# A change to a kernel

A Trainium2 kernel in raw Bass. Each change is traced through the code before it is run; then its result is given, and at the end why.

## The inputs

From the reference program:

~~~python
kernel_name = 'mk_gnn_preln_d2_gnn_r8_8cc54d'
~~~

The reference program's inputs, by name, type and shape:

~~~text
x: float32 [12500, 64]
src: int32 [212500]
dst: int32 [212500]
edge_attr_64: float32 [212500, 64]
L0_gnn_W1: float32 [64, 128]
L0_gnn_b1: float32 [128]
L0_gnn_W2: float32 [128, 64]
L0_gnn_b2: float32 [64]
L0_gnn_bn_gamma: float32 [64]
L0_gnn_bn_beta: float32 [64]
L1_gnn_W1: float32 [64, 64]
L1_gnn_b1: float32 [64]
L1_gnn_W2: float32 [64, 64]
L1_gnn_b2: float32 [64]
L1_gnn_ln_w: float32 [1]
L1_gnn_ln_b: float32 [1]
~~~

## The kernel

This version passes the check below. Parts that the changes do not touch are left out, as marked.

~~~python
from contextlib import ExitStack
import concourse.bass as bass
from concourse import mybir
ALU = mybir.AluOpType
ACT = mybir.ActivationFunctionType
F32 = mybir.dt.float32
I32 = mybir.dt.int32
F16 = mybir.dt.float16
BF16 = mybir.dt.bfloat16
FP8 = mybir.dt.float8e4
U16 = mybir.dt.uint16
X = mybir.AxisListType.X
# ... lines 13 to 17 left out
PN = 125
W = 96
NT = 10
# ... lines 21 to 42 left out
MAGIC = 12582912.0
GW = 0.8
NCH = 4
JH = 4
# ... lines 47 to 49 left out
def make_plan(k, D, built, groups, with_gather, at0, J, reach):
# ... lines 51 to 53 left out
    pe, act, dve, sp, pool = [], [], [], [], []
    seq = []
    if k == 0:
        seq = [("built", w) for w in built]
    else:
        old = [w for w in range(D) if w not in built]
        n_b = 0
        for q in range(D):
            if n_b < len(built) and q >= 6 and (q - 5) * len(built) >= n_b * (D - 7):
                seq.append(("built", built[n_b]))
                n_b += 1
            else:
                seq.append(("loaded", old.pop(0)))
        assert not old and n_b == len(built)
    b = at0["b"]
    for q, (kind, w) in enumerate(seq):
# ... lines 70 to 112 left out
    for c in range(J // JH):
        lo, hi = c * JH * PN, (c + 1) * JH * PN
        last = 0
        for u, (due, kind, v) in enumerate(use):
            a, b = (seq[v][1] * PN, (seq[v][1] + 1) * PN) if kind == "win" else reach(groups[v])
# ... lines 118 to 152 left out
    if k == 1:
        for q in range(NCH):
            j0, j1 = q * J // NCH, (q + 1) * J // NCH
# ... lines 156 to 160 left out
        for c in range(J // JH):
# ... lines 162 to 166 left out
        sp = [(t, kind, v) for t, kind, v in sp if kind != "fetch" or v >= 3]
# ... lines 168 to 172 left out
    pe, act, dve, sp = ([(kind, v) for _, kind, v in sorted(e)] for e in (pe, act, dve, sp))
    gats = [n for n, g in enumerate(groups) if g in with_gather]
    return dict(D=D, seq=seq, built=built, groups=groups, gats=gats, gat_of={n: i for i, n in enumerate(gats)},
                use=[(kind, v) for _, kind, v in use], turn=turn, pe=pe, act=act, dve=dve, sp=sp, done=done, early=cutpos, **at0)
def kernel_body(nc, x, src, dst, edge, W01, b01, W02, b02, gamma, beta,
                          W11, b11, W12, b12, ln_w, ln_b, src_turned, dst_turned, ends, row_first, group_first, out):
    E = src.shape[0]
    J = x.shape[1] // F
    N = J * PN
    G = E // (P * NT)
    R = (E - G * P * NT) // 2
    assert N == J * PN and 1 < R <= P and E == G * P * NT + 2 * R and (NSUB - 1) * SUB < PN <= NSUB * SUB == P
    NG = G + 1
    JF = J * F
    JC = J // NCH
    assert J % NCH == 0 and J % 2 == 0 and J % AP_STEP == 0 and J // AP_STEP == NAP
    D0, D1 = DENSE[0], DENSE[1]
    assert D1 == DENSE[2] and RED < D0 < D1
    QG = [(PN * d * (E // N) - MARGIN) // (P * NT) for d in DENSE]
    G0 = QG[0]
    KC = J * SUB // 2
# ... lines 194 to 201 left out
    pe, act, dve, pool, sp = nc.tensor, nc.scalar, nc.vector, nc.gpsimd, nc.sync
    engines = [pe, act, dve, pool, sp]
    with ExitStack() as ctx:
        def sb(name, shape, dt=F32):
            return ctx.enter_context(nc.sbuf_tensor(name, shape, dt))
        def sem(name):
            return ctx.enter_context(nc.semaphore(name))
        tables = [nc.dram_tensor(f"table{k}", [N, 3 * F], BF16, kind="Internal").ap() for k in range(3)]
        x1_dram = nc.dram_tensor("x1_dram", [N, F], F32, kind="Internal").ap()
        o_A = J * XC // 2
        n_A = J * P // 4
# ... lines 213 to 215 left out
        n_e = 3 * NT * FE
# ... lines 217 to 221 left out
        o_g = max(o_hb + 2 * JH * PN, o_e + JF)
        o_S = o_g + NSLOT * NT * 3 * F // 2
        o_v = o_S + NS * NT * W // 2
        o_q = o_v + 2 * F
        AR = o_q + 2 * FE
        n_st = JH * F * 2 + JH * 3 * F // 2
        assert 2 * n_st <= o_oh - o_e
        acc = sb("acc", [P, N + W])
        arena = sb("arena", [P, AR])
        X1 = arena[:, 0:JF]
        C = arena[:, o_A:o_A + JF]
        H = arena[:, o_A + JF:o_A + 2 * JF]
        assert 2 * JF == NA * n_A and JF <= o_A and 2 * J <= AR - o_v
        mean = arena[:, o_v:o_v + J]
        var = arena[:, o_v + J:o_v + 2 * J]
        w12a = arena[0:F, o_S:o_S + F]
        X1g = arena[:, o_e:o_e + JF]
        X1f = arena[:, o_A + 2 * n_A:o_A + 4 * n_A]
        assert 2 * D1 % NA == 2 and 2 * n_A == JF
        C2 = arena[:, o_e:o_e + JF]
        hbuf = [arena[:, o_hb + i * JH * PN:o_hb + (i + 1) * JH * PN] for i in range(2)]
# ... lines 243 to 249 stand in the diff
        modT = sb("modT", [P, NBLD], F16)
        lag = keyT[0:1, 0:2 * NG].bitcast(F32)
        oddT = sb("oddT", [P, NBLD], F16)
        iota1 = sb("iota1", [P, KC], F16)
        src_l = sb("src_l", [P, 2], I32)
        dst_l = sb("dst_l", [P, 2], I32)
        dstb_l = sb("dstb_l", [P, 1], I32)
        rel_l = sb("rel_l", [P, 5])
        relh_l = sb("relh_l", [P, 2], F16)
        base = sb("base", [1, NG], I32)
        rowid = sb("rowid", [P, 1], I32)
        rowf = sb("rowf", [P, 1])
        tile_p = sb("tile_p", [P, 2])
        ident = sb("ident", [P, P])
        identb = sb("identb", [P, P], BF16)
        ones = sb("ones", [P, P])
        w01 = sb("w01", [F, HID])
# ... lines 267 to 271 left out
        hst = sb("hst", [F, 2, J // JH])
        hneg = sb("hneg", [F, J // JH])
        bns = sb("bns", [F, 12])
        cst = sb("cst", [P, 2, J // JH])
        cneg = sb("cneg", [P, J // JH])
        lnwb = sb("lnwb", [P, 2])
        dis = sb("dis", [P, J])
        dis2 = sb("dis2", [P, J])
# ... lines 280 to 296 left out
        Xs = arena[:, 0:o_A].bitcast(BF16).rearrange("p (j x) -> p j x", x=XC)
        Xp = [Xs[:, :, i * F:(i + 1) * F] for i in range(3)]
        def part(o, k, n):
            return arena[:, o + k * n:o + (k + 1) * n]
# ... lines 301 to 308 left out
        def ebuf(k, i=0):
            return part(o_e + k * n_e, i, NT * FE)
        def e3(k):
            upper = part(o_e, k, n_e).bitcast(BF16)[:, 1:2 * n_e:2]
            return upper.rearrange("p (s t f) -> p t s f", s=3, t=NT)
        def gbuf(n):
            return part(o_g, n, NT * 3 * F // 2).bitcast(BF16).rearrange("p (t f) -> p t f", f=3 * F)
        def sbuf(n):
            return part(o_S, n, NT * W // 2).bitcast(BF16).rearrange("p (t w) -> p t w", w=W)
# ... lines 318 to 321 left out
        def node_x(i):
            return arena[:, o_e + i * n_st + 2 * JH * F:o_e + (i + 1) * n_st].bitcast(BF16).rearrange(
# ... lines 324 to 326 left out
        def qbuf(k):
            return part(o_q, k, FE)[0:W, :]
        order0 = []
        for n in range(max(G0, NG - G0)):
            order0 += [g for g in (G0 + n, n) if (g < NG if g >= G0 else n < G0) and (g != n or n < G0)]
        assert sorted(order0) == list(range(NG))
        l_src, l_dst, l_small, l_w, l_first = sem("l_src"), sem("l_dst"), sem("l_small"), sem("l_w"), sem("l_first")
        l_x = [sem(f"l_x{c}") for c in range(NCH)]
        l_xr = sem("l_xr")
        st_tab, st_x1, st_out = sem("st_tab"), sem("st_x1"), sem("st_out")
        k_iota, k_zero, v_seeds, l_spare = sem("k_iota"), sem("k_zero"), sem("v_seeds"), sem("l_spare")
        a_run, a_turn = sem("a_run"), sem("a_turn")
        m_mean, m_tiles, m_cen, m_sq, m_var, m_sd, m_rs, m_nrm, m_tnrm = (
            sem(n) for n in ("m_mean", "m_tiles", "m_cen", "m_sq", "m_var", "m_sd", "m_rs", "m_nrm", "m_tnrm"))
        v_ident, v_first, v_less, p_less = (sem(n) for n in ("v_ident", "v_first", "v_less", "p_less"))
        v_row, v_run, v_odd, v_mod, v_key = (sem(n) for n in ("v_row", "v_run", "v_odd", "v_mod", "v_key"))
        d_row = [sem(f"d_row{h}") for h in range(2)]
# ... lines 344 to 350 stand in the diff
        p_loop, a_loop = sem("p_loop"), sem("a_loop")
        v_set, a_dsq = sem("v_set"), sem("a_dsq")
        v_oh, p_bld, a_ev, p_app, v_fold = (sem(n) for n in ("v_oh", "p_bld", "a_ev", "p_app", "v_fold"))
        v_S, v_rest1, v_rest2, p_q, v_fq, p_win, v_add = (
            sem(n) for n in ("v_S", "v_rest1", "v_rest2", "p_q", "v_fq", "p_win", "v_add"))
        d_gat = [sem(f"d_gat{i}") for i in range(NSLOT)]
        d_edg = [sem(f"d_edg{i}") for i in range(NEDGE)]
        d_cnt = [sem(f"d_cnt{i}") for i in range(NA)]
        st_cnt = [sem(f"st_cnt{i}") for i in range(NA)]
        p_hid, a_hid, p_up, a_hout, a_hmean, a_hvar = (
            sem(n) for n in ("p_hid", "a_hid", "p_up", "a_hout", "a_hmean", "a_hvar"))
        p_sum, v_part = sem("p_sum"), sem("v_part")
        v_bvar, a_bsd, v_bn, a_aff, p_x1, a_sdeg, v_x1, v_w12 = (
            sem(n) for n in ("v_bvar", "a_bsd", "v_bn", "a_aff", "p_x1", "a_sdeg", "v_x1", "v_w12"))
        p_node, v_conv, a_nhi, p_self, a_scopy, v_nrest, a_nmid, v_nlo = (
            sem(n) for n in ("p_node", "v_conv", "a_nhi", "p_self", "a_scopy", "v_nrest", "a_nmid", "v_nlo"))
        st_node = [sem(f"st_node{i}") for i in range(2)]
# ... lines 368 to 383 stand in the diff
        edge_g = edge[0:G * P * NT, :].rearrange("(g p t) f -> g p t f", p=P, t=NT)
        edge_r = edge[G * P * NT:E, :].rearrange("(p t) f -> p t f", t=2)
        src_g = src[0:G * P * NT].rearrange("(g p t) -> g p t", p=P, t=NT)
        dst_g = dst[0:G * P * NT].rearrange("(g p t) -> g p t", p=P, t=NT)
        src_r = src[G * P * NT:E].rearrange("(p t) -> p t", t=2)
        dst_r = dst[G * P * NT:E].rearrange("(p t) -> p t", t=2)
        dst_row = dst[0:NROW * P].rearrange("(t e) -> t e", e=P)
        EG = P * NT
        NE = NC * P
        pairs = acc[:, 0:2 * NE].bitcast(I32)
        rows_i, fl = acc[:, 2 * NE:3 * NE].bitcast(I32), acc[:, 2 * NE:3 * NE]
        n_late = 3 * NE
        seed_w = acc[:, n_late:n_late + P].bitcast(I32)
        seed_k = acc[:, n_late + P:n_late + P + KC].bitcast(I32)
        assert n_late + P + KC <= N + W
        NG_ALL = NT * G
        dst_i = part(o_w, 0, NG_ALL).bitcast(I32)
        base_b = arena[:, o_w + NG_ALL:o_w + NG_ALL + NG].bitcast(I32)
# ... lines 402 to 413 left out
        iota = arena[:, o_r:o_r + P]
        run_f = arena[:, o_r + P:o_r + P + 4 * NC].rearrange("p (i c) -> p i c", c=NC)
        run_i = arena[:, o_r + P + 4 * NC:o_r + P + 5 * NC].bitcast(I32)
        run_b = arena[:, o_r + P + 5 * NC:o_r + P + 6 * NC].bitcast(I32)
        o_f = o_r + P + 6 * NC
        first_f = arena[:, o_f:o_f + 3 * NRB].rearrange("p (i c) -> p i c", c=NRB)
        run_first = arena[:, o_f + 3 * NRB:o_f + 4 * NRB].bitcast(I32)
        o_n = o_f + 4 * NRB
        less_m, scale_b = (arena[0:PN, o_n + i * J:o_n + (i + 1) * J] for i in range(2))
        assert o_n + 2 * J <= o_v
# ... lines 424 to 440 left out
        acc_j = acc[:, 0:N].rearrange("f (j p) -> f j p", p=PN)
        chunk = [(c * JC, (c + 1) * JC) for c in range(NCH)]
        def sp_load():
# ... lines 444 to 447 left out
            sp.dma_start(src_l[0:R, :], src_r).then_inc(l_small, 16)
            sp.dma_start(dst_l[0:R, :], dst_r).then_inc(l_small, 16)
            sp.dma_start(dstb_l[0:R, :], dst[G * EG:G * EG + 1].rearrange("(a b) -> a b", a=1).broadcast_to(
                [R, 1])).then_inc(l_small, 16)
            sp.dma_start(srcT[:, :, :], src_turned[:, :, G0:G]).then_inc(l_src, 16)
# ... lines 453 to 464 left out
            sp.dma_start(arena[PN:P, o_A:o_A + n], spare).then_inc(l_spare, 16)
        LN_ORDER = (3, 2, 0, 1)
        def act_load():
            for c in LN_ORDER:
                j0, j1 = chunk[c]
                for p0, p1 in bands():
                    act.dma_start(X1[p0:p1, j0 * F:j1 * F], x[p0:p1, j0 * F:j1 * F]).then_inc(l_x[c], 16)
# ... lines 472 to 491 left out
        def dve_late_constants():
# ... lines 493 to 498 left out
            less_p = float(NSUB * SUB - PN)
            V(dve.tensor_scalar(tile_p[:, 0:1], rowf[:, 0:1], float(NSUB), less_p, ALU.is_ge, ALU.mult))
            for i in range(2, P // NSUB):
                V(dve.tensor_scalar(tile_p[:, 1:2], rowf[:, 0:1], float(i * NSUB), less_p, ALU.is_ge, ALU.mult))
                V(dve.tensor_tensor(tile_p[:, 0:1], tile_p[:, 0:1], tile_p[:, 1:2], ALU.add))
            V(dve.tensor_scalar(bound, bound, tile_p[:, 0:1], None, ALU.subtract))
            V(dve.tensor_scalar(late, bound, float(D0 * PN), None, ALU.is_ge))
            V(dve.scalar_tensor_tensor(out=bound, in0=late, scalar=-float(RED * PN), in1=bound,
                                       op0=ALU.mult, op1=ALU.add))
            V(dve.tensor_scalar(limit, late, float((QG[1] - QG[0]) * EG), float(QG[0] * EG), ALU.mult, ALU.add))
        def dve_first_rows():
# ... lines 510 to 513 left out
            V(dve.tensor_scalar(tile, tile, MAGIC, None, ALU.add))
            V(dve.tensor_scalar(tile, tile, MAGIC, None, ALU.subtract))
            V(dve.scalar_tensor_tensor(out=node, in0=tile, scalar=-float(PN), in1=node, op0=ALU.mult, op1=ALU.add))
            V(dve.tensor_scalar(four, node, 1.0 / SUB, 0.5 / SUB - 0.5, ALU.mult, ALU.add))
            V(dve.tensor_scalar(four, four, MAGIC, None, ALU.add))
            V(dve.tensor_scalar(four, four, MAGIC, None, ALU.subtract))
            V(dve.scalar_tensor_tensor(out=node, in0=tile, scalar=float(NSUB), in1=four, op0=ALU.mult, op1=ALU.add))
# ... lines 521 to 547 left out
        def dve_runs(h):
# ... lines 549 to 554 left out
            V(dve.scalar_tensor_tensor(out=row, in0=row, scalar=float(P), in1=more, op0=ALU.mult, op1=ALU.add))
            dve.tensor_copy(run_b[:, c0:c1], row).then_inc(v_run, 1)
        def dve_limits():
            limit = run_f[:, 2, :]
            V(dve.tensor_tensor(limit, limit, run_f[:, 1, :], ALU.subtract))
# ... lines 560 to 574 left out
        def act_zero():
            act.wait_ge(v_seeds, 1)
            act.copy(acc[:, n_late:N + W], zero.broadcast_to([P, N + W - n_late])).then_inc(k_zero, 1)
# ... lines 578 to 581 left out
        def dve_keys(h):
# ... lines 583 to 588 left out
            V(dve.tensor_tensor(by_run(rel), dst_e, per_run(bound, c0, c1), ALU.subtract))
# ... lines 590 to 597 left out
            V(dve.tensor_scalar(flo, flo, MAGIC, None, ALU.add))
            V(dve.tensor_scalar(flo, flo, MAGIC, None, ALU.subtract))
            dve.scalar_tensor_tensor(out=mod, in0=flo, scalar=-float(PN), in1=sf, op0=ALU.mult, op1=ALU.add).then_inc(
# ... lines 601 to 627 left out
        def dve_lists():
            dve.wait_ge(l_dst, 2 * 16)
            firsts = base_b[:, 0:G].rearrange("p (a g) -> p a g", a=1).broadcast_to([P, NT, G])
            dve.tensor_tensor(relT[:, :, :], dst_i.rearrange("p (t g) -> p t g", g=G), firsts, ALU.subtract).then_inc(
                v_list, 1)
            dve.wait_ge(l_small, N_SMALL)
            V(dve.tensor_copy(rel_l[0:R, 0:2], dst_l[0:R, :]))
            V(dve.tensor_copy(rel_l[0:R, 4:5], dstb_l[0:R, :]))
            V(dve.tensor_scalar(rel_l[0:R, 2:4], rel_l[0:R, 0:2], rel_l[0:R, 4:5], None, ALU.subtract))
            dve.tensor_copy(relh_l[0:R, :], rel_l[0:R, 2:4]).then_inc(v_list, 1)
        def dve_check_lists():
# ... lines 639 to 642 left out
            V(dve.tensor_copy(mm[0:R, 12:14], rel_l[0:R, 2:4]))
            V(dve.tensor_reduce(mm[:, 14:15], mm[:, 0:14], X, ALU.max))
            V(dve.tensor_reduce(mm[:, 15:16], mm[:, 0:14], X, ALU.min))
            V(dve.tensor_scalar(mm[:, 0:1], mm[:, 14:15], float(W - 1), None, ALU.is_gt))
# ... lines 647 to 653 left out
            V(dve.tensor_scalar(mm[0:1, 0:1], mm[0:1, 0:1], float(LAG - 1) - STRIDE, None, ALU.is_gt))
            V(dve.tensor_scalar(mm[0:1, 1:2], mm[0:1, 1:2], float(1 - LAG) - STRIDE, None, ALU.is_lt))
# ... lines 656 to 676 left out
        def dve_first_center(c):
            j0, j1 = chunk[c]
            dve.tensor_tensor(v3(H, j0, j1), v3(X1, j0, j1), bc_f(mean, j0, j1), ALU.subtract).then_inc(m_cen, 1)
        def act_first_square(c):
            j0, j1 = chunk[c]
            act.wait_ge(m_cen, c + 1)
            act.activation(C[0:PN, j0 * F:j1 * F], H[0:PN, j0 * F:j1 * F], ACT.Square).then_inc(m_sq, 1)
# ... lines 684 to 687 left out
        def act_first_deviation():
            act.wait_ge(m_var, 2)
            act.wait_ge(m_tiles, 2)
            act.activation(var[0:PN, 0:J], var[0:PN, 0:J], ACT.Sqrt, bias=epst[0:PN, 0:1], scale=1.0 / F).then_inc(
                m_sd, 1)
        def dve_first_scale():
            dve.wait_ge(m_sd, 1)
            V(dve.reciprocal(var[0:PN, 0:J], var[0:PN, 0:J]))
            dve.tensor_tensor(scale_b[:, 0:J], less_m[:, 0:J], var[0:PN, 0:J], ALU.mult).then_inc(m_rs, 1)
            for c in range(2):
                j0, j1 = chunk[c]
                dve.scalar_tensor_tensor(out=v3(H, j0, j1), in0=v3(H, j0, j1), scalar=0.0, in1=bc_f(var, j0, j1),
                                         op0=ALU.max, op1=ALU.mult).then_inc(m_nrm, 1)
        def act_scale_tiles(c):
            j0, j1 = chunk[c]
            act.wait_ge(m_rs, 1)
            for j in range(j0, j1):
                last = act.activation(H[0:PN, j * F:(j + 1) * F], X1[0:PN, j * F:(j + 1) * F], ACT.Relu,
# ... lines 706 to 708 left out
        def act_hi(k, c):
            j0, j1 = chunk[c]
            act.copy(Xp[0][0:PN, j0:j1, :], v3(H, j0, j1)).then_inc(a_hi, 1)
        def quarters_to(k, c):
            return k * NCH + (LN_ORDER.index(c) if k == 0 else c) + 1
        def dve_rest(k, c):
            j0, j1 = chunk[c]
            dve.wait_ge(a_hi, quarters_to(k, c))
            dve.tensor_tensor(v3(C, j0, j1), v3(H, j0, j1), Xp[0][0:PN, j0:j1, :], ALU.subtract).then_inc(v_rest, 1)
        def act_mid(k, c):
            j0, j1 = chunk[c]
            act.wait_ge(v_rest, quarters_to(k, c))
            act.copy(Xp[1][0:PN, j0:j1, :], v3(C, j0, j1)).then_inc(a_mid, 1)
        def dve_lo(k, c):
            j0, j1 = chunk[c]
            dve.wait_ge(a_mid, quarters_to(k, c))
            dve.tensor_tensor(Xp[2][0:PN, j0:j1, :], v3(C, j0, j1), Xp[1][0:PN, j0:j1, :], ALU.subtract).then_inc(
                v_lo, 1)
        def sp_table(k, quarters):
            for c in quarters:
# ... lines 729 to 735 stand in the diff
        loops = [(c, j0, j0 + JH) for c, j0 in enumerate(range(0, J, JH))]
        NL = len(loops)
        assert JH * NL == J
        def dve_enter(k):
            if k == 0:
                for q in range(NEDGE):
                    V(dve.memset(ebuf(q).rearrange("p (t f) -> p t f", f=FE)[:, :, F:FE], 1.0))
                dve.memset(Xs[0:PN, :, 3 * F:3 * F + 1], 1.0).then_inc(v_set, 1)
        def pe_enter(k):
            if k == 0:
                pe.wait_ge(v_lo, NCH)
                pe.wait_ge(v_set, 1)
        def pool_enter(k):
            if k < 2:
                pool.wait_ge(st_tab, tab_done(k))
            else:
                for i in range(2):
# ... lines 753 to 755 left out
        for k in range(3):
            built = (range(D0), range(D0 - RED, D1), ())[k]
            groups = (order0, with_gather[1], with_gather[2])[k]
            pl = make_plan(k, DENSE[k], built, groups, with_gather[k], at0, J, reach)
# ... lines 760 to 763 left out
        def shape(g):
            return (P, NT) if g < G else (R, 2)
# ... lines 766 to 768 left out
        for k in range(3):
# ... lines 770 to 775 left out
            for q, (kind, w) in enumerate(pl["seq"]):
# ... lines 777 to 799 left out
        def dve_pass(k, early=None):
            pl = plans[k]
            fe = FE if k == 0 else F
            for kind, v in half(pl, "dve", early):
                if kind == "oh":
                    if k == 1 and v == pl["b"]:
                        dve.wait_ge(st_x1, NCH * NBAND * 16)
# ... lines 807 to 817 left out
                elif kind == "S":
# ... lines 819 to 822 left out
                    if g < G:
                        rel = relT[:, :, g:g + 1].broadcast_to([P, NT, W])
                        it = ps_i[:, 0:W].rearrange("p (a w) -> p a w", a=1).broadcast_to([P, NT, W])
                        dve.scalar_tensor_tensor(out=S, in0=rel, scalar=0.0, in1=it, op0=ALU.add,
                                                 op1=ALU.is_equal).then_inc(v_S, 1)
                    else:
                        rel = relh_l[0:R, :].rearrange("p (t a) -> p t a", a=1).broadcast_to([R, 2, W])
                        it = ps_i[0:R, 0:W].rearrange("p (a w) -> p a w", a=1).broadcast_to([R, 2, W])
                        dve.scalar_tensor_tensor(out=S[0:R, 0:2, :], in0=rel, scalar=0.0, in1=it, op0=ALU.add,
                                                 op1=ALU.is_equal).then_inc(v_S, 1)
                elif kind in ("rest1", "rest2"):
                    parts, nt = shape(pl["groups"][v])
# ... lines 835 to 839 left out
                    a = ebuf(e, i)[0:parts, 0:nt * FE]
                    upper = ebuf(e, i).bitcast(BF16)[0:parts, 1:2 * nt * FE:2]
                    dve.tensor_tensor(ebuf(e, i + 1)[0:parts, 0:nt * FE], a, upper,
                                      ALU.subtract).then_inc(v_rest1 if i == 0 else v_rest2, 1)
# ... lines 844 to 860 left out
                elif kind == "add":
# ... lines 862 to 872 left out
                    if kind_u == "grp":
                        g = pl["groups"][n]
                        b = dve.value_load(base[0:1, g:g + 1], min_val=0, max_val=N - 1)
# ... lines 876 to 878 left out
                    else:
                        w = pl["seq"][n][1]
# ... lines 881 to 883 left out
                elif kind == "conv":
# ... lines 885 to 887 left out
                    if v == 0 and k == 1:
                        dve.wait_ge(st_x1, NCH * NBAND * 16)
                        dve.wait_ge(k_cen, NCH - 1)
# ... lines 891 to 903 left out
                elif kind == "nrest":
                    dve.wait_ge(a_nhi, v + 1)
                    dve.tensor_tensor(v3(node_r(v % 2), 0, JH), v3(node_h(v % 2), 0, JH),
                                      node_x(v % 2)[0:PN, :, 0:F], ALU.subtract).then_inc(v_nrest, 1)
                elif kind == "nlo":
                    dve.wait_ge(a_nmid, v + 1)
                    dve.tensor_tensor(node_x(v % 2)[0:PN, :, 2 * F:3 * F], v3(node_r(v % 2), 0, JH),
                                      node_x(v % 2)[0:PN, :, F:2 * F], ALU.subtract).then_inc(v_nlo, 1)
# ... lines 912 to 930 left out
        def pe_pass(k, early=None):
# ... lines 932 to 934 left out
            for kind, v in half(pl, "pe", early):
# ... lines 936 to 945 left out
                elif kind == "app":
# ... lines 947 to 949 left out
                    if i == 0:
                        if pl["seq"][q][0] == "built":
# ... lines 952 to 956 left out
                    for j in range(i * AP_STEP, (i + 1) * AP_STEP):
                        if k == 1 and q == 0 and j % JC == 0:
                            pe.wait_ge(v_lo, NCH + j // JC + 1)
                        if k == 2 and q == 0 and j % JC == 0:
                            pe.wait_ge(d_xs[j // JC], NBAND * 16)
                        last = pe.matmul(ps_v[n % 2][0:PN, 0:xc], A(slot)[0:PN, j, 0:PN], Xs[0:PN, j, 0:xc],
                                         start=(j == 0), stop=(j == J - 1))
                    if i == NAP - 1:
                        last.then_inc(p_app, 1)
                elif kind == "grp":
                    g, n = pl["groups"][v], pl["f0"] + v
                    parts, nt = shape(g)
# ... lines 969 to 973 left out
                    if k == 0:
                        pe.wait_ge(v_rest2, v + 1)
                        for t in range(nt):
                            last = pe.matmul(ps_q, S[0:parts, t, :], e3(v % NEDGE)[0:parts, t, :, :],
                                             start=(t == 0), stop=(t == nt - 1 and not gathered))
                    if gathered:
# ... lines 980 to 982 left out
                        for t in range(nt):
                            last = pe.matmul(to, S[0:parts, t, :],
                                             gbuf(slot)[0:parts, t, :].rearrange("p (s f) -> p s f", s=3),
                                             start=(k > 0 and t == 0), stop=(t == nt - 1))
# ... lines 987 to 1000 left out
                elif kind == "loop":
# ... lines 1002 to 1007 left out
                    for j in range(j0, j1):
                        last = pe.transpose(ps_l[v % 3][0:F, (j - j0) * PN:(j - j0 + 1) * PN],
                                            H[0:PN, j * F:(j + 1) * F], ident[0:PN, 0:PN])
# ... lines 1011 to 1049 left out
        def act_pass(k, early=None):
            pl = plans[k]
            for kind, v in half(pl, "act", early):
# ... lines 1053 to 1112 left out
                elif kind == "dsq":
                    act.activation(acc[F:F + 1, 0:N], acc[F:F + 1, 0:N], ACT.Sqrt,
                                   bias=ones[F:F + 1, 0:1]).then_inc(a_dsq, 1)
        def pool_gather(k, i):
            pl = plans[k]
            g = pl["groups"][pl["gats"][i]]
            parts, nt = shape(g)
            slot = (pl["g0"] + i) % NSLOT
            for t in range(nt):
                idx = srcT[:, t, g - G0:g - G0 + 1] if g < G else src_l[0:R, t:t + 1]
                pool.indirect_dma_start(
                    out=gbuf(slot)[0:parts, t, :], out_offset=None, in_=tables[k],
                    in_offset=bass.IndirectOffsetOnAxis(ap=idx, axis=0)).then_inc(d_gat[slot], 16)
        def pool_pass(k):
            pl = plans[k]
            for i in range(len(pl["gats"])):
                if i >= NSLOT:
                    pool.wait_ge(p_q, pl["f0"] + pl["gats"][i - NSLOT] + 1)
                pool_gather(k, i)
        def sp_xs(k, c, signal):
# ... lines 1133 to 1139 stand in the diff
            if kept_before[k, v]:
                sp.wait_ge(st_cnt[slot], kept_before[k, v])
            sp.dma_start(part(o_A, slot, n_A).bitcast(I32), counts[pl["seq"][v][1]]).then_inc(d_cnt[slot], 16)
        def sp_pass(k):
            pl = plans[k]
            for kind, v in pl["sp"]:
                if kind == "edges":
                    g = pl["groups"][v]
                    parts, nt = shape(g)
                    if v >= NEDGE:
                        sp.wait_ge(p_q, v - NEDGE + 1)
                    to = ebuf(v % NEDGE).rearrange("p (t f) -> p t f", f=FE)
                    sp.dma_start(to[0:parts, 0:nt, 0:F], edge_g[g] if g < G else edge_r).then_inc(d_edg[v % NEDGE], 16)
                elif kind == "keep":
                    slot = (pl["s0"] + v) % NA
                    sp.wait_ge(a_ev, last_b[k, v])
                    sp.dma_start(counts[pl["seq"][v][1]], part(o_A, slot, n_A).bitcast(I32)).then_inc(
                        st_cnt[slot], 16)
                elif kind == "fetch" and (k == 2 or v >= 2):
                    n = pl["d0"] + v
                    if k == 2 or v >= NA:
                        sp.wait_ge(p_app, n - NA + 1)
                    else:
                        sp.wait_ge(v_lo, 2 * NCH)
                        sp.wait_ge(p_loop, min(NL, 13 * (v - 1)))
                    sp_fetch(k, v)
                elif kind == "fetch2":
                    sp.wait_ge(p_app, plans[2]["d0"] + v - NA + 1)
                    sp_fetch(2, v)
                elif kind == "tstore":
# ... lines 1170 to 1176 stand in the diff
                    sp.wait_ge(p_app, plans[2]["d0"])
                    need = max(i for i, (u, c) in enumerate(pl["done"]) if c * JH < j1 and (c + 1) * JH > j0)
                    for i in range(2):
                        sp.wait_ge(st_node[i], stored(need, i))
                    sp_xs(2, v, d_xs[v])
                elif kind == "xlast":
                    sp.wait_ge(p_app, pl["d0"] + D1 - 2)
                    for p0, p1 in bands():
                        sp.dma_start(X1f[p0:p1, :], x1v[p0:p1, :]).then_inc(l_xr, 16)
            if k == 0:
                sp.wait_ge(p_app, D0 - 2)
                for i in (2, 3):
                    sp.wait_ge(st_cnt[i], kept[0][i])
                for p0, p1 in bands():
                    sp.dma_start(H[p0:p1, :], x[p0:p1, :]).then_inc(l_xr, 16)
        v_chk = sem("v_chk")
        SUM_CHECK = (2, 3)
        SUM_GN = (4, 5)
        def slow_begin(k):
# ... lines 1196 to 1200 left out
            if k == 0:
                dve.memset(acc[:, :], 0.0).then_inc(t_cur, 1)
                dve.wait_ge(t_cur, 1)
                dve.sem_clear(t_cur)
                return
            for c in range(NCH):
                sp_xs(k, c, t_xs)
            pe.wait_ge(t_xs, NCH * NBAND * 16)
            pe.sem_clear(t_xs)
            for c, j0, j1 in loops:
# ... lines 1211 to 1214 left out
                last.then_inc(t_mm, 1)
                dve.wait_ge(t_mm, 1)
                dve.sem_clear(t_mm)
                dve.tensor_copy(acc_j[0:F, j0:j1, :],
                                ps_l[0][0:F, 0:(j1 - j0) * PN].rearrange("f (j p) -> f j p", p=PN)).then_inc(t_add, 1)
                dve.wait_ge(t_add, 1)
                dve.sem_clear(t_add)
                dve.sem_inc(t_go, 1)
                pe.wait_ge(t_go, 1)
                pe.sem_clear(t_go)
        def slow_group(k, g, parts, nt):
            rows_a = F + 1 if k == 0 else F
            if parts == P:
                a, b = src_g[ds(g, 1)], dst_g[ds(g, 1)]
                a, b = (v.rearrange("a p t -> (a p) t") for v in (a, b))
                e = edge_g[ds(g, 1)].rearrange("a p t f -> (a p) t f")
            else:
# ... lines 1232 to 1243 stand in the diff
                    out=gb[0:parts, t, :], out_offset=None, in_=tables[k],
                    in_offset=bass.IndirectOffsetOnAxis(ap=g_src[0:parts, t:t + 1], axis=0)).then_inc(t_gat, 16)
            pool.wait_ge(t_gat, 16 * nt)
            pool.dma_reset(range(t_gat.num, t_gat.num + 1))
            pool.sem_clear(t_gat)
            pool.sem_inc(t_gd, 1)
            dve.wait_ge(t_dst, 16)
            dve.sem_clear(t_dst)
            dve.tensor_copy(g_cur[0:parts, 0:nt], g_dst[0:parts, 0:nt]).then_inc(t_cur, 1)
            dve.wait_ge(t_cur, 1)
            dve.sem_clear(t_cur)
            if k == 0:
                dve.wait_ge(t_edg, 16)
                dve.sem_clear(t_edg)
                for i in range(2):
                    upper = ebuf(0, i).bitcast(BF16)[0:parts, 1:2 * nt * FE:2]
                    dve.tensor_tensor(ebuf(0, i + 1)[0:parts, 0:nt * FE], ebuf(0, i)[0:parts, 0:nt * FE], upper,
                                      ALU.subtract).then_inc(t_cur, 1)
                    dve.wait_ge(t_cur, 1)
                    dve.sem_clear(t_cur)
                dve.sem_inc(t_go, 1)
                pe.wait_ge(t_go, 1)
                pe.sem_clear(t_go)
            pe.wait_ge(t_gd, 1)
            pe.sem_clear(t_gd)
            with nc.Fori(0, (N + W - 1) // W, 1, engines=[pe.engine, dve.engine]) as w:
                cur = g_cur[0:parts, 0:nt].rearrange("p (t a) -> p t a", a=1).broadcast_to([parts, nt, W])
                it = ps_i[0:parts, 0:W].rearrange("p (a w) -> p a w", a=1).broadcast_to([parts, nt, W])
                dve.tensor_tensor(S[0:parts, 0:nt, :], cur, it, ALU.is_equal).then_inc(t_S, 1)
                pe.wait_ge(t_S, 1)
                pe.sem_clear(t_S)
                parts3 = [(t, i) for t in range(nt) for i in range(3)]
                if k == 0:
                    pe.matmul(ps_g[0:FE, 0:W], e3(0)[0:parts, 0, 0, :], S[0:parts, 0, :], start=True, stop=False)
                for t, i in parts3:
                    last = pe.matmul(ps_g[0:F, 0:W], gb[0:parts, t, i * F:(i + 1) * F], S[0:parts, t, :],
                                     start=(k > 0 and t == 0 and i == 0), stop=(k > 0 and t == nt - 1 and i == 2))
                if k == 0:
                    for t, i in parts3[1:]:
                        last = pe.matmul(ps_g[0:FE, 0:W], e3(0)[0:parts, t, i, :], S[0:parts, t, :], start=False,
                                         stop=(t == nt - 1 and i == 2))
                last.then_inc(t_mm, 1)
                dve.wait_ge(t_mm, 1)
                dve.sem_clear(t_mm)
                dve.tensor_scalar(g_cur[0:parts, 0:nt], g_cur[0:parts, 0:nt], float(W), None,
                                  ALU.subtract).then_inc(t_cur, 1)
                win = acc[0:rows_a, ds(w * W, W)]
                dve.tensor_tensor(win, win, ps_g[0:rows_a, 0:W], ALU.add).then_inc(t_add, 1)
                dve.wait_ge(t_add, 1)
                dve.sem_clear(t_add)
                dve.wait_ge(t_cur, 1)
                dve.sem_clear(t_cur)
            dve.sem_inc(t_end, 1)
            sp.wait_ge(t_end, 1)
            sp.sem_clear(t_end)
        def slow_perceptron(c):
            pe.matmul(ps_m(0), w01[:, :], hcol(c), start=True, stop=True).then_inc(t_hid, 1)
            act.wait_ge(t_hid, 1)
            act.sem_clear(t_hid)
            act.activation(hbuf[0][:, :], ps_m(0), ACT.Relu, bias=b01c[:, 0:1]).then_inc(t_relu, 1)
            pe.wait_ge(t_relu, 1)
            pe.sem_clear(t_relu)
            pe.matmul(ps_m(0)[0:F, :], w02[:, :], hbuf[0][:, :], start=True, stop=True).then_inc(t_up, 1)
            act.wait_ge(t_up, 1)
            act.sem_clear(t_up)
# ... lines 1309 to 1311 left out
            act.sem_clear(t_hout)
            act.activation(hneg[:, c:c + 1], hst[:, 0, c:c + 1], ACT.Copy, scale=-1.0 / (JH * PN)).then_inc(t_hmean, 1)
            act.wait_ge(t_hmean, 1)
            act.sem_clear(t_hmean)
# ... lines 1316 to 1318 left out
            pe.sem_clear(t_hvar)
        def slow_pass(k):
            slow_begin(k)
            with nc.Fori(0, G, 1, engines=[e.engine for e in engines]) as g:
                slow_group(k, g, P, NT)
            slow_group(k, None, R, 2)
            if k == 0:
                dve.sem_inc(t_go, 1)
                pe.wait_ge(t_go, 1)
                pe.sem_clear(t_go)
                for c in range(NL):
                    slow_perceptron(c)
                pe.sem_inc(t_fin, 1)
                dve.wait_ge(t_fin, 1)
        def slow_nodes(k):
            for c in range(NL):
                dve.sem_inc(t_go, 1)
                pe.wait_ge(t_go, 1)
                pe.sem_clear(t_go)
                pe_nodes(ps_n(0), c, w11 if k == 1 else w12b).then_inc(t_mm, 1)
                dve.wait_ge(t_mm, 1)
                dve.sem_clear(t_mm)
                if k == 1:
                    dve.scalar_tensor_tensor(out=v3(node_h(0), 0, JH), in0=node_got(k, 0), scalar=0.0,
                                             in1=bc_f(dis2, c * JH, (c + 1) * JH), op0=ALU.max,
                                             op1=ALU.mult).then_inc(t_hid, 1)
                    act.wait_ge(t_hid, 1)
                    act.sem_clear(t_hid)
                    act.copy(node_x(0)[0:PN, :, 0:F], v3(node_h(0), 0, JH)).then_inc(t_relu, 1)
                    dve.wait_ge(t_relu, 1)
                    dve.sem_clear(t_relu)
                    dve.tensor_tensor(v3(node_r(0), 0, JH), v3(node_h(0), 0, JH), node_x(0)[0:PN, :, 0:F],
                                      ALU.subtract).then_inc(t_up, 1)
                    act.wait_ge(t_up, 1)
                    act.sem_clear(t_up)
                    act.copy(node_x(0)[0:PN, :, F:2 * F], v3(node_r(0), 0, JH)).then_inc(t_hout, 1)
                    dve.wait_ge(t_hout, 1)
                    dve.sem_clear(t_hout)
                    dve.tensor_tensor(node_x(0)[0:PN, :, 2 * F:3 * F], v3(node_r(0), 0, JH),
                                      node_x(0)[0:PN, :, F:2 * F], ALU.subtract).then_inc(t_hvar, 1)
# ... lines 1359 to 1365 stand in the diff
                    sp.sem_inc(t_end, 1)
                else:
                    dve.scalar_tensor_tensor(out=v3(C2, c * JH, (c + 1) * JH), in0=node_got(k, 0), scalar=0.0,
                                             in1=bc_f(dis, c * JH, (c + 1) * JH), op0=ALU.max, op1=ALU.mult,
                                             accum_out=cst[0:PN, 0, c:c + 1]).then_inc(t_hid, 1)
                    act.wait_ge(t_hid, 1)
                    act.sem_clear(t_hid)
                    act.activation(cneg[0:PN, c:c + 1], cst[0:PN, 0, c:c + 1], ACT.Copy,
                                   scale=-1.0 / (JH * F)).then_inc(t_relu, 1)
                    act.wait_ge(t_relu, 1)
                    act.sem_clear(t_relu)
                    act.activation(ps_t[1][0:PN, 0:JH * F], C2[0:PN, c * JH * F:(c + 1) * JH * F], ACT.Square,
                                   bias=cneg[0:PN, c:c + 1], accum_out=cst[0:PN, 1, c:c + 1]).then_inc(t_end, 1)
                dve.wait_ge(t_end, 1)
                dve.sem_clear(t_end)
        def load_flag(i):
            for eng in engines:
# ... lines 1383 to 1386 left out
        TPC = NTG // NCH
        assert NTG == NCH * TPC and TG * FE <= 512
        def dve_batch_norm():
# ... lines 1390 to 1393 left out
            V(dve.tensor_scalar(mn, tot[:, 0:1], 1.0 / N, None, ALU.mult))
            V(dve.tensor_scalar(dif, hst[:, 0, :], 1.0 / (JH * PN), mn, ALU.mult, ALU.subtract))
            V(dve.tensor_tensor_reduce(dif, dif, dif, 1.0, 0.0, ALU.mult, ALU.add, dsum))
            dve.scalar_tensor_tensor(out=vr, in0=dsum, scalar=float(JH * PN), in1=tot[:, 1:2], op0=ALU.mult,
# ... lines 1398 to 1402 left out
            dve.tensor_tensor(shf, bncol[:, 2:3], shf, ALU.subtract).then_inc(v_bn, 1)
        def act_bn_root():
            act.wait_ge(v_bvar, 1)
            act.activation(bns[:, 4:5], bns[:, 4:5], ACT.Sqrt, bias=epst[0:F, 0:1], scale=1.0 / N).then_inc(a_bsd, 1)
# ... lines 1407 to 1428 left out
        def dve_x1(c):
# ... lines 1430 to 1432 left out
            for g in range(c * TPC, (c + 1) * TPC):
                _, a0, a1 = tgrp[g]
                dve.wait_ge(p_x1, g + 1)
                dve.tensor_tensor(v3(X1g, a0, a1), x1_got(g)[:, :, 0:F], v3(H, a0, a1), ALU.add).then_inc(v_x1, 1)
# ... lines 1437 to 1439 left out
        def dve_center(c):
            j0, j1 = chunk[c]
            dve.wait_ge(v_mean, c + 1)
            dve.tensor_tensor(v3(H, j0, j1), v3(X1g, j0, j1), bc_f(mean, j0, j1), ALU.subtract).then_inc(v_cen, 1)
        def pool_center(c):
            j0, j1 = chunk[c]
            pool.wait_ge(v_mean, c + 1)
            pool.tensor_tensor(v3(H, j0, j1), v3(X1g, j0, j1), bc_f(mean, j0, j1), ALU.subtract).then_inc(k_cen, 1)
        def act_square(c):
# ... lines 1449 to 1453 left out
            act.activation(C[0:PN, j0 * F:j1 * F], H[0:PN, j0 * F:j1 * F], ACT.Square).then_inc(a_sq, 1)
# ... lines 1455 to 1463 left out
        def dve_scale(c):
# ... lines 1465 to 1469 left out
            dve.scalar_tensor_tensor(out=v3(H, j0, j1), in0=v3(H, j0, j1), scalar=0.0, in1=bc_f(var, j0, j1),
# ... lines 1471 to 1477 left out
        def sp_x1():
            for c, (j0, j1) in enumerate(chunk):
                sp.wait_ge(v_x1, (c + 1) * TPC)
                for p0, p1 in bands():
                    sp.dma_start(x1v[p0:p1, j0 * F:j1 * F], X1g[p0:p1, j0 * F:j1 * F]).then_inc(st_x1, 16)
        pieces = [(j, j + PIECE) for j in range(0, J, PIECE)]
        assert J % PIECE == 0
        def pe_node_sum(n, t):
            pe.matmul(ps_s[0:PN, 0:n], ones[0:PN, 0:PN], t, start=True, stop=True).then_inc(p_sum, 1)
        def dve_graph_norm():
# ... lines 1488 to 1493 left out
            V(dve.tensor_scalar(mn, ps_s[0:PN, 0:1], 1.0 / (N * F), None, ALU.mult))
            V(dve.tensor_copy(m2, ps_s[0:PN, 1:2]))
            V(dve.tensor_scalar(dif, cst[0:PN, 0, :], 1.0 / (JH * F), mn, ALU.mult, ALU.subtract))
            dve.tensor_tensor_reduce(dif, dif, dif, 1.0, 0.0, ALU.mult, ALU.add, dsum).then_inc(v_part, 1)
            dve.wait_ge(p_sum, SUM_GN[1])
            dve.scalar_tensor_tensor(out=vr, in0=ps_s[0:PN, 0:1], scalar=float(JH * F), in1=m2, op0=ALU.mult,
# ... lines 1500 to 1504 left out
            dve.tensor_tensor(shf, lnwb[0:PN, 1:2], shf, ALU.subtract).then_inc(v_fb, 1)
# ... lines 1506 to 1516 left out
        def act_graph_norm():
            act.wait_ge(v_fv, 1)
            act.activation(sc[0:PN, 3:4], sc[0:PN, 3:4], ACT.Sqrt, bias=epst[0:PN, 0:1],
                           scale=1.0 / (N * F)).then_inc(a_fsd, 1)
# ... lines 1521 to 1524 left out
        def sp_store():
            for c, (j0, j1) in enumerate(pieces):
                sp.wait_ge(v_out, c + 1)
                for p0, p1 in bands():
                    sp.dma_start(out[p0:p1, j0 * F:j1 * F], X1f[p0:p1, j0 * F:j1 * F]).then_inc(st_out, 16)
            sp.wait_ge(st_out, len(pieces) * NBAND * 16)
            sp.wait_ge(st_tab, tab_done(1))
            sp.wait_ge(st_x1, NCH * NBAND * 16)
# ... lines 1533 to 1566 left out
        def dve_first():
# ... lines 1568 to 1574 left out
            dve_first_center(1)
            dve_lists()
            dve_first_var(0)
            dve_runs(0)
            dve_first_var(1)
            dve_first_scale()
            dve_check_lists()
            dve_runs(1)
            dve_limits()
            for c in LN_ORDER:
                dve_rest(0, c)
            dve_lo(0, 3)
            dve_lo(0, 2)
            dve_keys(0)
            dve_lo(0, 0)
            dve_lo(0, 1)
            dve_keys(1)
            dve_check_runs()
# ... lines 1593 to 1598 stand in the diff
            for h in range(2):
# ... lines 1600 to 1605 stand in the diff
        def sp_first():
            sp_load()
            sp_table(0, LN_ORDER)
            sp.wait_ge(a_turn, N_TURN)
            sp.wait_ge(v_set, 1)
            sp.wait_ge(l_spare, 16)
        def pe_second():
            pe_x1()
        def act_second():
            act_bn_root()
            for c in range(0, 7):
                act_affine(c)
            for g in range(0, 4):
                act_root_degrees(g)
            for c in range(7, 13):
                act_affine(c)
            act_square(0)
            for g in range(4, 8):
# ... lines 1624 to 1675 left out
        def pool_second():
            for c in range(1, NCH):
# ... lines 1678 to 1726 left out
def kernel(**inputs):
# ... lines 1728 to 1734 left out
    n_nodes, n_groups, n_rows = x.shape[0], src.shape[0] // (P * NT), src.shape[0] // P
    laid['x'] = x.reshape(-1, PN, F).transpose(1, 0, 2).reshape(PN, -1)
    for name, a in (('src_turned', src), ('dst_turned', dst)):
        laid[name] = a[0:n_groups * P * NT].reshape(n_groups, P, NT).transpose(1, 2, 0)
# ... lines 1739 to 1743 left out
    laid['group_first'] = dst[::P * NT].reshape(1, -1)
# ... lines 1745 to 1753 left out
~~~

## The check

Each version is built for the chip and then run in the instruction-level simulator with its race detector on. The run must end, and the outputs must be finite and agree with the reference within bounds. A version can fail by a data race, a semaphore race, a deadlock, NaN or inf, wrong values, a read of memory that it has not written, or a refusal by the build. The simulator fills memory that was never written with NaN and refuses most reads of bytes that still belong to an earlier tile. The race detector takes semaphore waits and drains, with what follows from them, as order. Queue order serves between TensorE's matmuls and transposes, except in the row-tile case below; on another engine it does not order a compute instruction's write after an earlier compute instruction's read, whatever the distance. It also counts as data races, when nothing orders them, two engines on one PSUM bank and 32-partition quadrant, reads included; two matmuls from different row tiles of one tiling mode into one bank and quadrant; and two Pool instructions in which different Q7 cores both read or both write the same 16 partitions, the cores being counted from each operand's start partition. A wait on an engine's compute instruction covers its earlier compute instructions. Most reads of SBUF or PSUM bytes last written under another tensor's name are refused, padding included.

## Change 1, to the kernel above

~~~diff
--- before.py
+++ after.py
@@ -243,7 +243,7 @@
         assert HID == P
         o_gl = o_hb + JH * PN
         g_src, g_dst = (arena[:, o_gl + i * NT:o_gl + (i + 1) * NT].bitcast(I32) for i in range(2))
-        g_cur = arena[:, o_gl + 2 * NT:o_gl + 3 * NT]
+        g_cur, g_j, g_f = (arena[:, o_gl + i * NT:o_gl + (i + 1) * NT] for i in range(2, 5))
         srcT = sb("srcT", [P, NT, G - G0], I32)
         relT = sb("relT", [P, NT, G], F16)
         keyT = sb("keyT", [P, NBLD], F16)
@@ -344,7 +344,7 @@
         d_run = [sem(f"d_run{h}") for h in range(2)]
         v_list, v_bad, v_flag = (sem(n) for n in ("v_list", "v_bad", "v_flag"))
         p_turn = sem("p_turn")
-        v_seq = sem("v_seq")
+        v_seq, k_own = sem("v_seq"), sem("k_own")
         v_mean, k_cen, v_cen, a_sq, v_var, a_sd, v_nrm = (
             sem(n) for n in ("v_mean", "k_cen", "v_cen", "a_sq", "v_var", "a_sd", "v_nrm"))
         a_hi, v_rest, a_mid, v_lo = sem("a_hi"), sem("v_rest"), sem("a_mid"), sem("v_lo")
@@ -368,16 +368,20 @@
         d_xs = [sem(f"d_xs{i}") for i in range(NCH)]
         a_cmean, a_cvar = sem("a_cmean"), sem("a_cvar")
         v_fv, a_fsd, v_fb, a_fin, v_out = (sem(n) for n in ("v_fv", "a_fsd", "v_fb", "a_fin", "v_out"))
-        t_src, t_dst, t_edg, t_gat, t_gd, t_cur, t_S, t_mm, t_add, t_end, t_go, t_fin = (
+        t_src, t_dst, t_edg, t_gat, t_gd, t_cur, t_S, t_mm, t_add, t_end, t_go, t_fin, t_idx = (
             sem(n) for n in ("t_src", "t_dst", "t_edg", "t_gat", "t_gd", "t_cur", "t_S", "t_mm", "t_add", "t_end",
-                             "t_go", "t_fin"))
+                             "t_go", "t_fin", "t_idx"))
         t_hid, t_relu, t_up, t_hout, t_hmean, t_hvar, t_xs, t_tab = (
             sem(n) for n in ("t_hid", "t_relu", "t_up", "t_hout", "t_hmean", "t_hvar", "t_xs", "t_tab"))
-        tally = {"seq": 0, "sum": 0}
+        tally = {"seq": 0, "own": 0}
         def V(ins):
             tally["seq"] += 1
             ins.then_inc(v_seq, 1)
             dve.wait_ge(v_seq, tally["seq"])
+        def K(ins):
+            tally["own"] += 1
+            ins.then_inc(k_own, 1)
+            pool.wait_ge(k_own, tally["own"])
         STRIDE = float(P * NT) * N / E
         def reach(g):
             return STRIDE * g - LAG, STRIDE * g + LAG + W
@@ -729,7 +733,7 @@
                 j0, j1 = chunk[c]
                 sp.wait_ge(v_lo, quarters_to(k, c))
                 for p0, p1 in bands():
-                    sp.dma_start(tables[k].rearrange("(j p) f -> p j f", p=PN)[p0:p1, j0:j1, :],
+                    sp.dma_start(tables[k].rearrange("(p j) f -> p j f", p=PN)[p0:p1, j0:j1, :],
                                  Xs[p0:p1, j0:j1, 0:3 * F]).then_inc(st_tab, 16)
         def tab_done(k):
             return (k + 1) * NCH * NBAND * 16
@@ -1133,7 +1137,7 @@
             j0, j1 = chunk[c]
             for p0, p1 in bands():
                 sp.dma_start(Xs[p0:p1, j0:j1, 0:3 * F],
-                             tables[k].rearrange("(j p) f -> p j f", p=PN)[p0:p1, j0:j1, :]).then_inc(signal, 16)
+                             tables[k].rearrange("(p j) f -> p j f", p=PN)[p0:p1, j0:j1, :]).then_inc(signal, 16)
         def sp_fetch(k, v):
             pl = plans[k]
             slot = (pl["s0"] + v) % NA
@@ -1170,7 +1174,7 @@
                     c = pl["done"][v][1]
                     sp.wait_ge(v_nlo, v + 1)
                     for p0, p1 in bands():
-                        sp.dma_start(tables[2].rearrange("(j p) f -> p j f", p=PN)[p0:p1, c * JH:(c + 1) * JH, :],
+                        sp.dma_start(tables[2].rearrange("(p j) f -> p j f", p=PN)[p0:p1, c * JH:(c + 1) * JH, :],
                                      node_x(v % 2)[p0:p1]).then_inc(st_node[v % 2], 16)
                 elif kind == "xload":
                     j0, j1 = chunk[v]
@@ -1232,12 +1236,32 @@
                 a, b = src_r, dst_r
                 e = edge_r
             sp.dma_start(g_src[0:parts, 0:nt], a).then_inc(t_src, 16)
+            dve.wait_ge(t_src, 16)
+            dve.sem_clear(t_src)
+            idx, j, f = (v[0:parts, 0:nt] for v in (g_src, g_j, g_f))
+            for step in range(6):
+                if step == 0:
+                    ins = dve.tensor_copy(f, idx)
+                elif step == 1:
+                    ins = dve.tensor_scalar(j, f, 1.0 / PN, 0.5 / PN - 0.5, ALU.mult, ALU.add)
+                elif step == 2:
+                    ins = dve.tensor_scalar(j, j, MAGIC, None, ALU.add)
+                elif step == 3:
+                    ins = dve.tensor_scalar(j, j, MAGIC, None, ALU.subtract)
+                elif step == 4:
+                    ins = dve.tensor_scalar(f, f, float(J), None, ALU.mult)
+                else:
+                    ins = dve.scalar_tensor_tensor(out=idx, in0=j, scalar=-float(N - 1), in1=f, op0=ALU.mult, op1=ALU.add)
+                ins.then_inc(t_cur, 1)
+                dve.wait_ge(t_cur, 1)
+                dve.sem_clear(t_cur)
+            dve.sem_inc(t_idx, 1)
             sp.dma_start(g_dst[0:parts, 0:nt], b).then_inc(t_dst, 16)
             if k == 0:
                 to = ebuf(0).rearrange("p (t f) -> p t f", f=FE)
                 sp.dma_start(to[0:parts, 0:nt, 0:F], e).then_inc(t_edg, 16)
-            pool.wait_ge(t_src, 16)
-            pool.sem_clear(t_src)
+            pool.wait_ge(t_idx, 1)
+            pool.sem_clear(t_idx)
             gb, S = gbuf(0), sbuf(0)
             for t in range(nt):
                 pool.indirect_dma_start(
@@ -1359,7 +1383,7 @@
                     sp.wait_ge(t_hvar, 1)
                     sp.sem_clear(t_hvar)
                     for p0, p1 in bands():
-                        sp.dma_start(tables[2].rearrange("(j p) f -> p j f", p=PN)[p0:p1, c * JH:(c + 1) * JH, :],
+                        sp.dma_start(tables[2].rearrange("(p j) f -> p j f", p=PN)[p0:p1, c * JH:(c + 1) * JH, :],
                                      node_x(0)[p0:p1]).then_inc(t_tab, 16)
                     sp.wait_ge(t_tab, NBAND * 16)
                     sp.sem_clear(t_tab)
@@ -1593,6 +1617,15 @@
             dve.wait_ge(a_turn, N_TURN)
             dve_enter(0)
             dve_bad()
+        def pool_table_rows(idx, j, f):
+            K(pool.tensor_copy(f, idx))
+            K(pool.tensor_scalar(j, f, 1.0 / PN, 0.5 / PN - 0.5, ALU.mult, ALU.add))
+            K(pool.tensor_scalar(j, j, MAGIC, None, ALU.add))
+            K(pool.tensor_scalar(j, j, MAGIC, None, ALU.subtract))
+            K(pool.tensor_scalar(f, f, float(J), None, ALU.mult))
+            K(pool.tensor_scalar(j, j, -float(N - 1), None, ALU.mult))
+            K(pool.tensor_tensor(f, j, f, ALU.add))
+            K(pool.tensor_copy(idx, f))
         def pool_first():
             pool_iotas()
             pool_rows()
@@ -1600,6 +1633,9 @@
                 pool_runs(h)
             pool.wait_ge(l_src, 16)
             pool.wait_ge(l_small, N_SMALL)
+            pool.wait_ge(v_rest, NCH)
+            pool_table_rows(srcT.rearrange("p t g -> p (t g)"), H[:, 0:NT * (G - G0)], H[:, JF // 2:JF // 2 + NT * (G - G0)])
+            pool_table_rows(src_l[0:R, :], H[0:R, 0:2], H[0:R, 2:4])
             pool.wait_ge(v_bad, 1)
             pool.wait_ge(p_turn, N_TURN)
             pool_enter(0)
~~~

### Trace

1. Hunks in order.
- `g_j`, `g_f` are added in the arena at `o_gl+3*NT` to `o_gl+5*NT`.
- Semaphores `k_own` and `t_idx` are added. `tally["sum"]` becomes `tally["own"]`, and helper `K` is added.
- `sp_table`, `sp_xs`, `tstore` and the table store in `slow_nodes` change `(j p) f` to `(p j) f`.
- `slow_group` gains six DVE steps on `g_src`, and Pool waits `t_idx` instead of `t_src`.
- `pool_table_rows` is added. `pool_first` calls it on `srcT` and `src_l` with scratch in `H`, after a wait on `v_rest`.

2. Are the row numbers right? Node n = j*125 + p. The old row was n, and the new row is p*J + j = n*J - j*(PN*J) + j = n*J - j*(N-1). The code forms `f*J` and `j*(-(N-1))` and adds them.
- n=0: j = round(0.004-0.5) = 0, so the row is 0.
- n=124: 0.992+0.004-0.5 = 0.496 rounds to 0, so the row is 124*J.
- n=125: 1+0.004-0.5 = 0.504 rounds to 1, so the row is 125J-(N-1) = 1.
- n=N-1: j=J-1, so the row is (N-1)(J-(J-1)) = N-1.

The nearest rounding boundary is 0.004 away, far above fp32 error for quotients of this kind. Products stay near N*J, exact below 2^24 for J around a hundred. The mapping is sound.

3. Do all table users agree? Stores come from `sp_table` (tables 0 and 1), `tstore` and `slow_nodes` (table 2). Linear loads go through `sp_xs`. Gathers use `srcT`/`src_l` or `g_src`. All printed ones are converted. `srcT` is converted once and then used in all three passes, and `g_src` is reloaded for every group. No double conversion is visible.

4. `tally["sum"]` is gone. The printed `pe_node_sum` increments `p_sum` directly, and the waits use `SUM_GN`/`SUM_CHECK` constants. No printed line reads the key, and left-out lines cannot be judged.

5. `slow_group`, first trip. SP loads `g_src` and increments `t_src` by 16. DVE waits, clears, runs six steps each with `t_cur` incremented, waited and cleared, then increments `t_idx`. Pool waits, clears and gathers.

On the next trip, can `t_idx` rise before Pool's clear? DVE passes `t_mm` only after PE took `t_gd`, which Pool raises after its clear, so the clear is ordered. The SP reload of `g_src` follows `t_end`, after the gathers' `t_gat`. Step 5 writes int32 from exact fp32 integers. `g_j` and `g_f` are written before use. They need 50 columns from `o_gl`, inside the second `hbuf`, whose width is `JH*PN` = 500. This path closes.

6. Operands of `pool_table_rows`: all are SBUF, fp32 or int32, on Pool, with no PSUM. Every operand starts at partition 0, so core k always has the same 16 partitions. `K` waits after each instruction, including the last `tensor_copy(idx, f)`, so the gathers see finished indices. `srcT` is covered by `l_src`, and `src_l` by `l_small`.

7. Is H free of its earlier users on partitions 0..124? `dve_rest(0,c)` reads H and increments `v_rest`, and it waits `a_hi` first, so ACT's copy is covered too. Four increments make `v_rest>=4`. `dve_lo` and `act_mid` touch C and Xp, not H. Those earlier readers are closed by `pool.wait_ge(v_rest, NCH)`.

8. The scratch is `H[:, 0:NT*(G-G0)]` and `H[:, JF // 2:JF // 2 + NT*(G-G0)]`, all 128 partitions. Who else writes partitions 125 to 127? `sp_load` ends with `sp.dma_start(arena[PN:P, o_A:o_A+n], spare).then_inc(l_spare, 16)`. H starts at `o_A+JF`, and the count slots span `NA*n_A == 2*JF` from `o_A`. H is therefore slots 2 and 3 if NA is 4. The `keep` stores send `part(o_A, slot, n_A)` on all partitions, and the purpose of the spare fill is evidently to give the last three partitions contents for every slot. The value of `n` is in left-out lines. If it spans the slots, the fill covers H.

The only printed wait on `l_spare` is SP's, at the end of `sp_first`. Pool waits `l_src`, `l_small` and `v_rest`. The first two are other DMAs, and the Trainium skill (DMA: Bandwidth & Descriptors) says the ordering a kernel author has is the completion semaphore. The `v_rest` chain runs through X1 loads and LayerNorm on `0:PN`, and no printed line in it waits `l_spare`. Pool's `tensor_copy(f, idx)` on partitions 125..127 and the spare DMA then have no order between them.

9. The later writers of H: in pass 0 the counts are built and ACT evicts them into the slots (`a_ev`), the third and fourth window landing in the H bytes. What holds ACT until Pool's scratch is done? `k_own` is waited by Pool alone. PE enters on `v_lo` and `v_set`, both from DVE, and neither depends on Pool's conversion. DVE raises `v_bad` for Pool, which is the wrong direction.

The one path from Pool is `d_gat`, through a gathered group on PE. It helps only if such a group stands before the third window's build in the plan. That plan code is left out. The gathers also need the table to be stored first, which makes it natural for several builds to precede them. This is a second unordered pair: Pool writes or reads of the scratch against ACT's eviction write.

10. Does the old code already order Pool there? Before the change Pool touched `H` nowhere in `pool_first`, so no wait for this purpose was needed. `p_turn` and `v_bad` hold Pool back and do not hold others for Pool. The closing edge would have to come by chance.

11. Deadlock: Pool now waits `v_rest` 4 before `v_bad`. DVE reaches four `dve_rest` from `a_hi` and `m_nrm` work, with no wait on the moved Pool part in print. Two more semaphores leave the printed total under the 256 on the core, of which some are reserved. Neither ends the run.

12. Weighing: arithmetic, layout, the slow path and operand legality hold. The weak place is the scratch in `H`, guarded only against earlier readers. It meets the spare-partition DMA first, if that fill spans the slots, and then ACT's evictions into slots 2 and 3. The deciding lengths and plan order are not printed, so a pass stays possible. The forecast is a data race on the H bytes.

Verdict before the run: it fails with a data race (chance of passing: 42 in 100).

### Result

The version failed with a data race.

~~~text
RaceCondition: Single-core race (core 0)
WRITE(arena) without proper synchronization with prior op WRITE(arena) that updates l_spare to 16, but this WRITE only waited on l_spare >= 0. The prior op is SDMA packets on HWDGE queue of SP (qSPDynamicHW) engines 0,1,2 (#20 on engine 0).
Prior Instruction I-994 :  SP DMACopy out=[dt.float32@arena_set+4254450:[[33958, 3], [1, 12800]]] in=[dt.float32@in_x_dram_set:[[12800, 3], [1, 12800]]] queue=qSPDynamicHW mode=Copy oob_is_err=True cce_op=AluOpType.bypass single_packet=False ant_dge_precooked=True  update:S[l_spare]+=16
Current Instruction I-939 :  PL TensorCopy wait:S[v_rest]>=4 out=[dt.float32@arena_set+19300:[[33958, 128], [1, 780]]] in=[dt.int32@srcT_set:[[780, 128], [1, 780]]]  update:S[k_own]++1
~~~

## Trying a fix

Step 8 of the trace found this: the prior write is SP's spare fill, 3 partitions by 12800 columns, updating `l_spare`; the current one is Pool's first `tensor_copy`, 128 partitions by 780 columns at 19300, waiting only on `v_rest`. Step 9's missing order towards ACT's evictions needs its own wait.

~~~diff
--- before.py
+++ after.py
@@ -1616,4 +1616,5 @@
             dve_check_runs()
             dve.wait_ge(a_turn, N_TURN)
+            dve.wait_ge(k_own, 16)
             dve_enter(0)
             dve_bad()
@@ -1635,4 +1636,5 @@
             pool.wait_ge(l_small, N_SMALL)
             pool.wait_ge(v_rest, NCH)
+            pool.wait_ge(l_spare, 16)
             pool_table_rows(srcT.rearrange("p t g -> p (t g)"), H[:, 0:NT * (G - G0)], H[:, JF // 2:JF // 2 + NT * (G - G0)])
             pool_table_rows(src_l[0:R, :], H[0:R, 0:2], H[0:R, 2:4])
~~~

Pool now starts its scratch after the spare fill. Two calls of eight `K` steps bring `k_own` to 16, so DVE's `v_set` and its one-hot work follow the last scratch read, and with them PE's builds, ACT's evictions and the `keep` stores. Pool's printed waits before it converts are on `sp_load`'s transfers and on `v_rest`, which DVE raises before its new wait, so no printed cycle arises. The risk is a left-out wait in `sp_load`, or a left-out user of `H` between `dve_rest` and `dve_enter`. Chance of passing: 79 in 100.

The patched version passed the check.

The run confirms that the wait on `l_spare` orders Pool's scratch behind the fill; the patched version was not run on a chip. The try's "Step 9's missing order towards ACT's evictions needs its own wait" guessed at left-out plan code: no message shows that pair, and no run tested the `k_own` wait alone. That wait is more order than the reported fault needs.

## Why change 1 failed

The deciding rule is on the Trainium skill's page "DMA: Bandwidth & Descriptors": a transfer's data has landed once its full completion count has arrived. Pool's waits on `l_src` and `l_small` count other DMAs and do not show that the fill has landed. Before the change no printed line of `pool_first` touched `H`, so SP's own wait at the end of `sp_first` was enough.

A chip could be harmed too. If the fill landed between Pool's steps, it would replace the scratch in partitions 125 to 127 with values of `x`, and `srcT` would hold wrong rows for real edges. A fill that had already landed would do nothing.

The trace in hindsight. The forecast was right, and by the real cause. Step 8 decided it, though it left "The value of `n` is in left-out lines" open. The message settles it: 12800 columns are four slots of 3200, so the fill covers both scratch areas.

Step 9 goes too far where it states "This is a second unordered pair" as a fact. The message names the fill alone, and whether ACT's evictions already follow Pool's scratch, through a gathered group, rests on left-out plan code. Step 12 builds on the same unproven pair in "and then ACT's evictions into slots 2 and 3". The patched version's `dve.wait_ge(k_own, 16)` makes that order explicit, and no printed run shows that it was missing.

Step 10's "Pool touched `H` nowhere in `pool_first`" rests on left-out lines. The passing run of the patched version is consistent with the arithmetic of step 2. It also shows that neither Pool's wait on `v_rest` nor the two added waits close a cycle.

To carry over. When a change borrows an existing buffer as scratch over all 128 partitions, list every earlier writer and reader of each partition range, small fill DMAs included. For each such DMA that no other wait or drain already orders, require a wait on its completion semaphore on the borrowing engine, or a chain that contains that wait.
